# A change to a kernel

A Trainium2 kernel in raw Bass. Each change is traced through the code before it is run; then its result is given, and at the end why.

## The inputs

The reference program's inputs, by name, type and shape:

~~~text
x: float32 [8, 128, 256]
ctx_2048: float32 [8, 128, 256]
mask_SxS2_bc0: bool [128, 128]
mask_BxS2_bk0: bool [8, 128]
g_xattn: float32 [1]
g_ffn: float32 [1]
L0_xattn_Wq: float32 [256, 256]
L0_xattn_bq: float32 [256]
L0_xattn_Wk: float32 [64, 256]
L0_xattn_bk: float32 [64]
L0_xattn_Wv: float32 [64, 256]
L0_xattn_bv: float32 [64]
L0_xattn_Wo: float32 [256, 256]
L0_xattn_bo: float32 [256]
L0_ffn_router_w: float32 [256, 16]
L0_ffn_gate_w: float32 [16, 256, 96]
L0_ffn_up_w: float32 [16, 256, 96]
L0_ffn_down_w: float32 [16, 96, 256]
~~~

## The kernel

This version passes the check below. Parts that the changes do not touch are left out, as marked.

~~~python
import numpy as np
from contextlib import ExitStack
import concourse.bass as bass
from concourse import mybir
P = 128
NB = 8
L = 128
NT = NB * L
D = 256
DC = D // P
HD = 8
G = 8
R = 4
GH = G // 2
QR = GH * HD
NQ = 2
TH = NT // NQ
TPH = NB // NQ
E = 16
F = 96
EPS = 1e-5
BIG = float(2 ** 100)
SCALE = 1.0 / float(np.sqrt(np.float32(HD)))
VW = 32
KR = 3 * QR + 2 * G
KZ = 3
LEAD = 12
CH = NB * G
FT = E * F // P
UL = 3
WR = 3
GUC = 2 * DC * P
C_ID, C_G, C_IOTA, C_EPS, C_MH, C_E, C_N = 0, 128, 144, 160, 168, 176, 180
# ... lines 34 to 38 left out
ALU = mybir.AluOpType
ACT = mybir.ActivationFunctionType
X = mybir.AxisListType.X
# ... lines 42 to 54 left out
def expert_rows():
    e = np.arange(2 * E)[:, None] % E
    return (np.arange(FT * P)[None, :] // F == e).astype(np.bool_)
def build(nc, x, ctx_in, m_qk, m_pad, g_x, g_f, Wq, bq, Wk, bk, Wv, bv, Wo, bo, Rw, Gw, Uw, Dw, consts, pick, out):
    es = ExitStack()
    with es:
        def sb(name, shape, dt=F32):
            return es.enter_context(nc.sbuf_tensor(name, shape, dt))
        def sem(name):
            return es.enter_context(nc.semaphore(name))
# ... lines 65 to 70 left out
        xn = sb("xn", [P, NB, D])
# ... lines 72 to 74 left out
        NQW, NKW = DC * D, DC * P
        w_t = sb("w_t", [P, FT * P + NT], F32R)
        wq = [w_t[:, i * NQW:(i + 1) * NQW].rearrange("p (c n) -> p c n", c=DC) for i in range(2)]
        wkv = [w_t[:, 2 * NQW + i * NKW:2 * NQW + (i + 1) * NKW].rearrange("p (c n) -> p c n", c=DC) for i in range(2)]
        wo = [sb(f"wo{i}", [P, DC, D], F32R) for i in range(2)]
        rw_n = sb("rw_n", [P, DC, E])
        rw = [sb(f"rw{i}", [P, DC, P], F32R) for i in range(2)]
        xT = [sb(f"xT{i}", [P, DC, NT], F32R) for i in range(2)]
        cT = [sb(f"cT{i}", [P, DC, NT], F32R) for i in range(2)]
        NBC = 2 * R + 3
        bperm = sb("bperm", [NBC, P])
        bias = sb("bias", [P, 16])
        q4 = sb("q4", [P, 2, R, NT], F32R)
        k4 = sb("k4", [P, 2, NT], F32R)
# ... lines 89 to 92 left out
        pad_u = sb("pad_u", [P, NB * L], U8)
        mqk = sb("mqk", [P, L])
        padf = sb("padf", [P, NB * L])
        cmask = sb("cmask", [P, NB, L], BF16)
        bo_b = sb("bo_b", [P, D])
        gate = sb("gate", [P, 2])
        tg = sb("tg", [P, 2])
        stats = sb("stats", [P, NB, 6])
# ... lines 101 to 136 left out
        def gu_view(t, flat):
            return t[:].rearrange(flat)[:, 0:WR * GUC].rearrange("p (s m c f) -> p s m c f", s=WR, m=2, c=DC)
# ... lines 139 to 142 left out
        bank = [es.enter_context(nc.psum_tensor(f"bank{i}", [P, 512], F32)) for i in range(8)]
        d_cst, d_wkv, d_wq, d_wo, d_ctx, d_x, d_b, d_bo, d_mask, d_gate, d_rw, d_pick = (
            sem(n) for n in ("d_cst", "d_wkv", "d_wq", "d_wo", "d_ctx", "d_x", "d_b", "d_bo", "d_mask", "d_gate",
                             "d_rw", "d_pick"))
# ... lines 147 to 149 left out
        pool_init = sem("pool_init")
        pool_step = sem("pool_step")
        mask_ok = sem("mask_ok")
# ... lines 153 to 156 left out
        rstd_ok = sem("rstd_ok")
        xn_ok = sem("xn_ok")
        brow_ok = sem("brow_ok")
        d_q4 = [[sem(f"d_q4_{h}_{r}") for r in range(R)] for h in range(NQ)]
        job_done = sem("job_done")
        job_hi = sem("job_hi")
        job_lo = sem("job_lo")
        q_lo = sem("q_lo")
        k_ok = sem("k_ok")
        v_ok = sem("v_ok")
# ... lines 167 to 174 left out
        masks_f = sem("masks_f")
# ... lines 176 to 187 left out
        fin_ok = sem("fin_ok")
        PHASE_A = [("wkv",), ("c", 0, 0), ("c", 0, 1), ("wq",), ("x", 0, 0), ("x", 0, 1), ("bias",), ("kv", 0),
                   ("q", 0, 0), ("q", 0, 1), ("c", 1, 0), ("c", 1, 1), ("MT", 0)]
        AT_SLOT = {("vn", 0): 0, ("wo",): 8, ("x", 1, 0): 5, ("x", 1, 1): 6,
                   ("kv", 1): 3, ("q", 1, 0): 8, ("q", 1, 1): 11, ("vn", 1): 16}
        NORM_SLOT = {}
        for b in range(NB):
            if b:
# ... lines 196 to 202 left out
        ROUTE = {"SC": (48, 73), "SN": (49, 75), "best": (51, 76), "weights": (53, 77), "CT": (55, 78)}
# ... lines 204 to 206 left out
        ORDER = [(t, h) for h in range(NQ) for t in range(WR)] + [(t, h) for t in range(WR, FT) for h in range(NQ)]
        LASTN = {t: max(n for n, (u, _) in enumerate(ORDER) if u == t) for t in range(FT)}
        UP_SLOT = {0: 64, 1: 66, 2: 70, 3: 74, 4: 76, 5: 78}
        CB_SLOT = {0: 65, 1: 69, 2: 71, 3: 79}
        DOWN_SLOT = {0: 68, 1: 71, 2: 76}
        SLOTS = 82
        for n, s in CB_SLOT.items():
            AT_SLOT["CB", n] = s
        LATER = sorted(AT_SLOT, key=lambda j: AT_SLOT[j])
        LATER += [("CB", n) for n in range(len(CB_SLOT), len(ORDER))]
        JOBS = PHASE_A + LATER
        NA = len(PHASE_A)
        jn = {j: n for n, j in enumerate(JOBS)}
        ALL = (0, 1, 2, 3)
        hn, count = {}, 0
        for j in JOBS:
            if j[0] in ("wkv", "wq", "wo", "c", "x", "kv", "q", "AT", "YT"):
                hn[j] = count
                count += {"q": 4, "kv": 2}.get(j[0], 1)
        ln = {j: n for n, j in enumerate(j for j in JOBS if j[0] not in ("MT", "q", "kv"))}
        def emptied(j):
            if j[0] == "MT":
                return mt_ok, j[1] + 1
            if j[0] == "q":
                return q_lo, R * j[1] + 2 * (j[2] + 1)
            if j[0] == "kv":
                return k_ok, 2 * (j[1] + 1)
            return job_lo, ln[j] + 1
        BANK = {j: 2 + n % 6 if n < NA else 6 + n % 2 for n, j in enumerate(JOBS)}
        def jbank(j):
            return bank[BANK[j]]
        def before(j):
            same = [k for k in JOBS[:jn[j]] if BANK[k] == BANK[j]]
            return same[-1] if same else None
        def issued(s):
            return min(CH, LEAD + s + 1)
        def ahead(s):
            return range(issued(s - 1), issued(s))
        def jobs_at(s):
            return [j for j in LATER if AT_SLOT.get(j) == s]
        def takes_at(s):
            return ([(j, (2, 3)) for j in jobs_at(s - 2) if j[0] == "q"] +
                    [(j, (0, 1) if j[0] == "q" else ALL) for j in jobs_at(s - 1)])
        def toks(t):
            return slice(t * L, (t + 1) * L)
        def half(h):
            return slice(h * TH, (h + 1) * TH)
        def pieces(t):
            out_, at = [], P * t
            while at < P * (t + 1):
                e = at // F
                n = min((e + 1) * F, P * (t + 1)) - at
                out_.append((e, at - e * F, at - e * F + n, at - P * t))
                at += n
            return out_
        block = es.enter_context(nc.Block())
        @block.sync
        def _(sp):
            sp.dma_start(x_sb[:, 0:2, :], x[0:2].rearrange("b p d -> p b d")).then_inc(d_x0, 16)
            sp.dma_start(x_sb[:, 2:TPH, :], x[2:TPH].rearrange("b p d -> p b d")).then_inc(d_x, 16)
            sp.dma_start(c_sb[:, 0:TPH, :], ctx_in[0:TPH].rearrange("b p d -> p b d")).then_inc(d_ctx, 16)
            sp.dma_start(wq_n[:], Wq.rearrange("(o p) d -> p o d", p=P)).then_inc(d_wq, 16)
            for hf in range(2):
                sp.dma_start(bperm[hf * R:(hf + 1) * R, 0:QR].rearrange("r (g d) -> r g d", g=GH),
                             bq.rearrange("(h g r d) -> h r g d", h=2, g=GH, r=R)[hf]).then_inc(d_b, 16)
            sp.dma_start(bperm[2 * R:2 * R + 2, 0:QR], bk.rearrange("(h n) -> h n", h=2)).then_inc(d_b, 16)
            sp.dma_start(bperm[NBC - 1:NBC, :].rearrange("a (u n) -> a u n", u=2),
                         bv.rearrange("(a n) -> a n", a=1).unsqueeze(1).to_broadcast([1, 2, 64])).then_inc(d_b, 16)
            sp.dma_start(gate[:, 0:1], g_x.rearrange("(a n) -> a n", a=1).to_broadcast([P, 1])).then_inc(d_gate, 16)
            sp.dma_start(gate[:, 1:2], g_f.rearrange("(a n) -> a n", a=1).to_broadcast([P, 1])).then_inc(d_gate, 16)
            sp.dma_start(bo_b[:], bo.rearrange("(a n) -> a n", a=1).to_broadcast([P, D])).then_inc(d_bo, 16)
            sp.dma_start(pad_u[:], m_pad.rearrange("(a b) k -> a (b k)", a=1).to_broadcast([P, NB * L])).then_inc(d_mask, 16)
            sp.dma_start(mqk_u[:], m_qk).then_inc(d_mask, 16)
            def copy_queries(h):
                for r in range(R):
                    sp.wait_ge(job_hi, hn["q", h, r // 2] + 2 * (r % 2 + 1))
                    sp.dma_start(q4[2 * QR:3 * QR, :, r, half(h)].bitcast(F32),
                                 q4[0:QR, :, r, half(h)].bitcast(F32)).then_inc(d_q4[h][r], 16)
            sp.wait_ge(d_x, 16)
            sp.dma_start(x_sb[:, TPH:NB, :], x[TPH:NB].rearrange("b p d -> p b d")).then_inc(d_x, 16)
            sp.wait_ge(d_ctx, 16)
            sp.dma_start(c_sb[:, TPH:NB, :], ctx_in[TPH:NB].rearrange("b p d -> p b d")).then_inc(d_ctx, 16)
            sp.dma_start(wo_n[:], Wo.rearrange("(o p) d -> p o d", p=P)).then_inc(d_wo, 16)
            sp.dma_start(rw_n[:], Rw.rearrange("(c p) e -> p c e", p=P)).then_inc(d_rw, 16)
            sp.dma_start(pick_n[:], pick).then_inc(d_pick, 16)
            copy_queries(0)
            sp.wait_ge(job_done, jn["c", 1, 1] + 1)
            sp.wait_ge(mask_ok, 1)
            for t in range(FT):
                if t >= WR:
                    sp.wait_ge(wd_ok, t - WR + 1)
                s = t % WR
                for m, W in enumerate((Gw, Uw)):
                    for e, f0, f1, at in pieces(t):
                        sp.dma_start(raw_gu[:, s, m, :, at:at + f1 - f0],
                                     W[e, :, f0:f1].rearrange("(c p) f -> p c f", p=P)).then_inc(d_raw[s], 16)
                sp.dma_start(raw_d[:, s], Dw.rearrange("e f d -> (e f) d")[t * P:(t + 1) * P]).then_inc(d_raw[s], 16)
                if t == WR - 1:
                    copy_queries(1)
            for y in range(NB // 2):
                sp.wait_ge(fin_ok, y + 1)
                sp.dma_start(out[2 * y:2 * y + 2].rearrange("b p d -> p b d"), x_sb[:, 2 * y:2 * y + 2]).then_inc(d_out, 16)
            sp.wait_ge(d_out, 16 * (NB // 2))
        raw_count = []
        for t in range(FT):
            raw_count.append(16 * (2 * len(pieces(t)) + 1) + (raw_count[t - WR] if t >= WR else 0))
        @block.gpsimd
        def _(pool):
            n_own = [0]
            def step(ins):
                n_own[0] += 1
                ins.then_inc(pool_step, 1)
                pool.wait_ge(pool_step, n_own[0])
            def inverse_deviation(k, t0, n):
                pool.wait_ge(var_ok, k + 1)
                step(pool.tensor_tensor(vare[:, t0:t0 + n], mv[:, t0:t0 + n, 1], cst[:, C_EPS:C_EPS + n], ALU.add))
                pool.tensor_tensor(rstd[:, t0:t0 + n], vare[:, t0:t0 + n], cst[:, C_MH:C_MH + n],
                                   ALU.pow).then_inc(rstd_ok, 1)
# ... lines 325 to 328 left out
            inverse_deviation(0, 0, TPH)
            pool.wait_ge(pool_init, 2)
            pool.memset(vz[:, :, :, HD:HD + 1], 1.0)
            pool.memset(mt[:].bitcast(F32), 0.0)
            pool.tensor_copy(ident_b[:], ident).then_inc(pool_init, 1)
            def separate_keys(b):
                if b >= KZ:
                    pool.wait_ge(st_done, G * (b - KZ + 1))
                s = b % KZ
                for hf in range(2):
                    if b == 0:
                        pool.wait_ge(k_ok, hf + 1)
                    g = slice(GH * hf, GH * (hf + 1))
                    ins = pool.tensor_tensor(
                        kz[0:KR, s, g],
                        k4[0:KR, hf, toks(b)].bitcast(F32).unsqueeze(1).to_broadcast([KR, GH, L]),
                        cst[0:KR, C_G + GH * hf:C_G + GH * (hf + 1)].unsqueeze(2).to_broadcast([KR, GH, L]), ALU.mult)
                    ins.then_inc(kz_ok, 1)
            pool.wait_ge(masks_f, 2)
            pool.tensor_tensor(cmask[:], padf[:].rearrange("p (b k) -> p b k", b=NB),
                               mqk[:].unsqueeze(1).to_broadcast([P, NB, L]), ALU.add).then_inc(mask_ok, 1)
            separate_keys(0)
            separate_keys(1)
            separate_keys(2)
            inverse_deviation(1, TPH, TPH)
            pool.wait_ge(tg_ok, 1)
            pool.wait_ge(d_bo, 16)
            step(pool.tensor_tensor(bo_b[:], bo_b[:], tg[:, 0:1].to_broadcast([P, D]), ALU.mult))
            pool.wait_ge(d_x, 32)
            pool.tensor_tensor(xb_sb[:], x_sb[:], bo_b[:].unsqueeze(1).to_broadcast([P, NB, D]), ALU.add).then_inc(xb_ok, 1)
            def split_weights(t):
                s = t % WR
                pool.wait_ge(d_raw[s], raw_count[t])
                if t == 0:
                    pool.wait_ge(job_done, jn["kv", 1] + 1)
                gu = raw_gu[:, s]
                if t >= WR:
                    pool.wait_ge(u_done, LASTN[t - WR] + 1)
                step(pool.tensor_tensor(w_gu[0][:, s], gu, zero[:].unsqueeze(2).unsqueeze(3).to_broadcast([P, 2, DC, P]), ALU.add))
# ... lines 368 to 395 left out
        def _(sc):
            sc.dma_start(cst[:], consts).then_inc(d_cst, 16)
            sc.dma_start(wkv_n[0:64, :], Wk).then_inc(d_wkv, 16)
            sc.dma_start(wkv_n[64:128, :], Wv).then_inc(d_wkv, 16)
            def high(j, parts=ALL):
                sc.wait_ge(job_done, jn[j] + 1)
                ps, k = jbank(j), j[0]
                if k == "wkv":
                    ins = nc.scalar.copy(wkv[0], ps[:, 0:NKW].rearrange("p (c n) -> p c n", c=DC))
                elif k == "wq":
                    for c in range(DC):
                        ins = nc.scalar.copy(wq[0][:, c].rearrange("p (r g d) -> p r g d", r=R, g=G),
                                             ps[:, c * D:(c + 1) * D].rearrange("p (g r d) -> p r g d", g=G, r=R))
                elif k == "wo":
                    ins = nc.scalar.copy(wo[0][:], ps[:].rearrange("p (c n) -> p c n", c=DC))
                elif k in ("c", "x"):
                    ins = nc.scalar.copy((cT if k == "c" else xT)[0][:, j[2], half(j[1])], ps[:])
                elif k == "kv":
                    if j[1] == 0:
                        sc.wait_ge(pool_init, 1)
                    for hf in range(2):
                        ins = nc.scalar.activation(k4[0:QR, hf, half(j[1])], ps[QR * hf:QR * (hf + 1), :],
                                                   ACT.Identity, bias=bias[QR * hf:QR * (hf + 1), 2 * R + hf:2 * R + hf + 1])
                        if hf == 0:
                            ins.then_inc(job_hi, 1)
                elif k == "q":
                    for i in parts:
                        hf, r, src = i % 2, 2 * j[2] + i // 2, QR * i
                        ins = nc.scalar.activation(q4[0:QR, hf, r, half(j[1])], ps[src:src + QR, :], ACT.Identity,
                                                   bias=bias[src:src + QR, hf * R + r:hf * R + r + 1])
                        if i != parts[-1]:
                            ins.then_inc(job_hi, 1)
                elif k == "MT":
                    rows = slice(3 * QR, KR)
                    src = ps[rows, :].rearrange("p (r q) -> p r q", r=R)
                    nc.scalar.copy(q4[rows, 0, :, toks(j[1])], src)
                    nc.scalar.copy(q4[rows, 1, :, toks(j[1])], src).then_inc(mt_ok, 1)
                    return
                elif k == "AT":
                    if j[1]:
                        sc.wait_ge(job_done, jn["WO", j[1] - 1] + 1)
                    ins = nc.scalar.copy(aT[0][:], ps[:, 0:D].rearrange("p (c q) -> p c q", c=DC))
                elif k == "YT":
                    ins = nc.scalar.copy(xT[0][:, :, toks(j[1])], ps[:, 0:D].rearrange("p (c q) -> p c q", c=DC))
                ins.then_inc(job_hi, 1)
            def take_values(h):
                nc.scalar.activation(vT[64:128, half(h)], jbank(("kv", h))[64:128, :], ACT.Identity,
                                     bias=bias[64:128, NBC - 1:NBC]).then_inc(v_ok, 1)
            for j in PHASE_A:
                if j == ("kv", 0):
                    sc.wait_ge(d_gate, 32)
                    nc.scalar.activation(tg[:], gate[:], ACT.Tanh).then_inc(tg_ok, 1)
                    sc.wait_ge(*emptied(("bias",)))
                if j in hn:
                    high(j)
                if j == ("q", 0, 1):
                    take_values(0)
            high(("MT", 0))
            def copy_o(b, hf):
                sc.wait_ge(pv_done, 2 * b + hf + 1)
                if b:
                    sc.wait_ge(job_done, jn["TO", b - 1, hf] + 1)
                nc.scalar.copy(o_sb[:, hf], bank[4 + hf][:]).then_inc(o_ok, 1)
            def silu(n):
                sc.wait_ge(g_done, n + 1)
                if n >= 2:
                    sc.wait_ge(u_free, n - 1)
                nc.scalar.activation(act_g[:, n % 2], bank[0][:], ACT.Silu).then_inc(a_ok, 1)
            for s in range(SLOTS):
                for j, parts in takes_at(s):
                    if j in hn or j[0] == "MT":
                        high(j, parts)
                    if j == ("kv", 1):
                        take_values(1)
                if s < CH:
                    b, i = s // G, s % G
                    sc.wait_ge(st_done, s + 1)
                    if b and i % 4 == 0:
                        sc.wait_ge(pv_done, 2 * (b - 1) + i // 4 + 1)
                    nc.scalar.activation(pT[:, i // 4, i % 4, :], bank[2 + s % 2][:], ACT.Exp,
                                         scale=SCALE).then_inc(p_done, 1)
# ... lines 477 to 486 left out
        def _(ve):
            n_own = [0]
            def own(ins):
                n_own[0] += 1
                return ins.then_inc(vec, 1)
            def settle():
                ve.wait_ge(vec, n_own[0])
            def statistics(t0, n):
                for t in range(t0, t0 + n):
                    own(nc.vector.bn_stats(stats[:, t], x_sb[:, t]))
                settle()
                for t in range(t0, t0 + n):
                    ins = nc.vector.bn_aggr(mv[:, t], stats[:, t])
                ins.then_inc(var_ok, 1)
            def normalise(k, t0, n):
                ve.wait_ge(rstd_ok, k + 1)
                for t in range(t0, t0 + n):
                    ins = nc.vector.tensor_scalar(xn[:, t], x_sb[:, t], mv[:, t, 0:1], rstd[:, t:t + 1],
                                                  ALU.subtract, ALU.mult)
                ins.then_inc(xn_ok, 1)
            def minus(dst, ps, hi):
                return nc.vector.tensor_tensor(dst, ps, hi.bitcast(F32), ALU.subtract)
            def minus_biased(dst, ps, col, hi):
                return nc.vector.scalar_tensor_tensor(dst, ps, col, hi.bitcast(F32), ALU.add, ALU.subtract)
            def take(j, parts=ALL):
                ps, k = jbank(j), j[0]
                ve.wait_ge(job_done, jn[j] + 1)
                if j in hn and k not in ("q", "kv"):
                    ve.wait_ge(job_hi, hn[j] + 1)
                if k == "bias":
                    ins = nc.vector.tensor_copy(bias[:, 0:NBC], ps[:, 0:NBC])
# ... lines 518 to 529 left out
                elif k == "kv":
                    s = half(j[1])
                    for hf in range(2):
                        ve.wait_ge(job_hi, hn[j] + hf + 1)
                        nc.vector.tensor_copy(k4[QR:2 * QR, hf, s], k4[0:QR, hf, s].bitcast(F32))
                        minus_biased(k4[2 * QR:3 * QR, hf, s], ps[QR * hf:QR * (hf + 1), :],
                                     bias[0:QR, 2 * R + hf:2 * R + hf + 1], k4[0:QR, hf, s]).then_inc(k_ok, 1)
                    return
                elif k == "vn":
                    ve.wait_ge(pool_init, 3)
                    ins = nc.vector.tensor_copy(vz[:, j[1] * TPH:(j[1] + 1) * TPH, :, 0:HD],
                                                ps[:, 0:TPH * 64].rearrange("p (b g d) -> p b g d", b=TPH, g=G))
                elif k == "q":
                    for i in parts:
                        ve.wait_ge(job_hi, hn[j] + i + 1)
                        hf, r, src = i % 2, 2 * j[2] + i // 2, QR * i
                        ins = minus_biased(q4[QR:2 * QR, hf, r, half(j[1])], ps[src:src + QR, :],
                                           bias[0:QR, hf * R + r:hf * R + r + 1], q4[0:QR, hf, r, half(j[1])])
                        if hf:
                            ins.then_inc(q_lo, 1)
                    return
                elif k == "TO":
                    _, b, hf = j
                    v = ps[:].rearrange("p (r j c) -> p r j c", r=R, c=VW)
                    if b:
                        ve.wait_ge(*emptied(("TO", b - 1, hf)))
                        ve.wait_ge(job_done, jn["AT", b - 1] + 1)
                    own(nc.vector.reciprocal(rden[:, hf], v[:, :, :, HD]))
                    settle()
# ... lines 559 to 593 left out
            take(("c", 0, 0))
            take(("c", 0, 1))
            take(("wq",))
            ve.wait_ge(d_b, 64)
            nc.vector.tensor_copy(bperm[0:2 * R + 2, QR:P].rearrange("p (u n) -> p u n", n=QR),
                                  bperm[0:2 * R + 2, 0:QR].unsqueeze(1).to_broadcast([2 * R + 2, P // QR - 1, QR])).then_inc(brow_ok, 1)
            take(("x", 0, 0))
            take(("x", 0, 1))
            ve.wait_ge(d_mask, 32)
            nc.vector.tensor_scalar(mqk[:], mqk_u[:], -BIG, None, ALU.mult).then_inc(masks_f, 1)
            nc.vector.tensor_scalar(padf[:], pad_u[:], -BIG, None, ALU.mult).then_inc(masks_f, 1)
            take(("bias",))
            take(("kv", 0))
            take(("q", 0, 0))
            def row_max(n):
                r, hf = n % G // 2, n % 2
                ve.wait_ge(s_done, n + 1)
                if n >= G:
                    ve.wait_ge(m_parts, n // G)
                nc.vector.tensor_reduce(mneg[:, r, 4 * hf:4 * hf + 4], bank[n % 2][:].rearrange("p (g k) -> p g k", g=4),
                                        X, ALU.max, negate=True).then_inc(max_ok, 1)
            def max_parts(b):
                ve.wait_ge(max_ok, G * (b + 1))
                if b:
                    ve.wait_ge(job_done, jn["MT", b - 1] + 1)
                else:
                    ve.wait_ge(pool_init, 3)
                own(nc.vector.tensor_copy(mt[:, :, 3 * QR:3 * QR + G], mneg[:]))
                settle()
                nc.vector.tensor_tensor(mt[:, :, 3 * QR + G:KR], mneg[:], mt[:, :, 3 * QR:3 * QR + G].bitcast(F32), ALU.subtract).then_inc(m_parts, 1)
# ... lines 624 to 658 left out
            def gated(n):
                ve.wait_ge(a_ok, n + 1)
                ve.wait_ge(u_done, n + 1)
                if n == 0:
                    ve.wait_ge(pv_done, 2 * NB)
                if n >= UL:
                    ve.wait_ge(job_lo, ln["CB", n - UL] + 1)
                nc.vector.tensor_tensor(h_su[:, n % UL], act_g[:, n % 2], bank[1][:], ALU.mult).then_inc(u_free, 1)
            def weigh(n):
                j = ("CB", n)
                ve.wait_ge(u_free, n + 1)
                ve.wait_ge(job_done, jn[j] + 1)
                if n:
                    ve.wait_ge(h_ok, n)
                nc.vector.tensor_tensor(h_all, h_su[:, n % UL], jbank(j)[:], ALU.mult).then_inc(job_lo, 1)
                ve.wait_ge(*emptied(j))
                if n >= 2:
                    ve.wait_ge(y_done, 2 * (n - 1))
                own(nc.vector.tensor_copy(hh[:, n % 2], h_all))
                settle()
                nc.vector.tensor_tensor(hl[:, n % 2], h_all, hh[:, n % 2].bitcast(F32), ALU.subtract).then_inc(h_ok, 1)
            take(("q", 0, 1), (0, 1))
            for n in range(G):
                row_max(n)
                if n == 1:
                    take(("q", 0, 1), (2, 3))
            max_parts(0)
            for n in range(G, LEAD):
                row_max(n)
            take(("c", 1, 0))
            take(("c", 1, 1))
            ve.wait_ge(d_x, 32)
            for s in range(SLOTS):
                if s == 0:
                    statistics(TPH, TPH)
                if s == 20:
                    ve.wait_ge(pool_init, 4)
                    ve.wait_ge(d_rw, 16)
                    own(nc.vector.tensor_copy(rw[0][:, :, 0:E], rw_n[:]))
                    settle()
                    nc.vector.tensor_tensor(rw[1][:, :, 0:E], rw_n[:], rw[0][:, :, 0:E].bitcast(F32), ALU.subtract).then_inc(rw_ok, 1)
                for j, parts in takes_at(s):
                    if j[0] == "CB":
                        weigh(j[1])
                    elif j[0] != "MT":
                        take(j, parts)
                for n in ahead(s):
                    row_max(n)
                    if n % G == G - 1:
                        max_parts(n // G)
                if s == 2:
                    normalise(1, TPH, TPH)
                for b in range(NB):
                    if s == NORM_SLOT[b]:
                        normalise(NQ + b, b, 1)
                for h in range(NQ):
                    if s == ROUTE["best"][h]:
                        best_two(h)
# ... lines 717 to 732 left out
        def _(pe):
            def mm(dst, a, b, start, stop):
                return nc.tensor.matmul(dst, a, b, start=start, stop=stop, skip_group_check=True)
            def three(dst, st, mv_, chunks, first=True):
                terms = [(st[0], mv_[0]), (st[0], mv_[1]), (st[1], mv_[0])]
                last = None
                for c in range(chunks):
                    for k, (a, b) in enumerate(terms):
                        last = mm(dst, a(c), b(c), first and c == 0 and k == 0, c == chunks - 1 and k == 2)
                return last
            def job(j):
# ... lines 744 to 820 left out
                elif k == "CB":
# ... lines 822 to 824 left out
                    ins = mm(ps[:], pick_r[:, t * P:(t + 1) * P], cwT[:, half(h)], True, True)
                ins.then_inc(job_done, 1)
            for j in PHASE_A[:NA - 1]:
                job(j)
            def scores_q(n):
                b, r, hf = n // G, n % G // 2, n % 2
                if n >= 2:
                    pe.wait_ge(max_ok, n - 1)
                if n % G < 2:
                    pe.wait_ge(kz_ok, 2 * b + hf + 1)
                if b % TPH == 0 and hf == 0:
                    pe.wait_ge(q_lo, R * (b // TPH) + r + 1)
                    pe.wait_ge(d_q4[b // TPH][r], 16)
                s, g4, ps = b % KZ, slice(4 * hf, 4 * hf + 4), bank[n % 2]
                mm(ps[:], q4[0:3 * QR, hf, r, toks(b)], kz[0:3 * QR, s, g4].rearrange("p g k -> p (g k)"), True, False)
                mm(ps[:], ident_b[:], cmask[:, b].unsqueeze(1).to_broadcast([P, 4, L]), False, True).then_inc(s_done, 1)
            def scores_k(n):
                b, g = n // G, n % G
                if n >= 2:
                    pe.wait_ge(p_done, n - 1)
                if g == 0:
                    pe.wait_ge(*emptied(("MT", b)))
                s, ps = b % KZ, bank[2 + n % 2][:].rearrange("p (r q) -> p r q", r=R)
                mm(ps, cmask[:, b], ident_b[:].unsqueeze(1).to_broadcast([P, R, L]), True, False)
                mm(ps, kz[0:KR, s, g], q4[0:KR, g // GH, :, toks(b)], False, True).then_inc(st_done, 1)
            def weigh_values(b, hf):
                pe.wait_ge(p_done, G * b + 4 * hf + 4)
                if b:
                    pe.wait_ge(o_ok, 2 * (b - 1) + hf + 1)
                for j in range(4):
                    ins = mm(bank[4 + hf][VW * j:VW * (j + 1), :], vz[:, b, 4 * hf + j], pT[:, hf, j], True, True)
                ins.then_inc(pv_done, 1)
            def up(n):
                t, h = ORDER[n]
                s = t % WR
                pe.wait_ge(w_ok, t + 1)
                pe.wait_ge(*emptied(("YT", (h + 1) * TPH - 1)))
                if n == 0:
                    pe.wait_ge(max_ok, CH)
                for m, done, free in ((0, g_done, a_ok), (1, u_done, u_free)):
                    if n:
                        pe.wait_ge(free, n)
                    three(bank[m][:], [lambda c, i=i: w_gu[i][:, s, m, c] for i in range(2)],
                          [lambda c, i=i: xT[i][:, c, half(h)] for i in range(2)], DC).then_inc(done, 1)
            def down(n):
# ... lines 870 to 873 left out
                if n == 0:
                    pe.wait_ge(p_done, CH)
                    pe.wait_ge(o_ok, 2 * NB)
                for u in range(TPH):
# ... lines 878 to 880 left out
                    if u % 2:
                        ins.then_inc(y_done, 1)
            pe.wait_ge(mask_ok, 1)
            pe.wait_ge(pool_init, 3)
            for n in range(LEAD):
                scores_q(n)
            job(("MT", 0))
            for s in range(SLOTS):
# ... lines 889 to 910 left out
_INS = ['x', 'ctx_2048', 'mask_SxS2_bc0', 'mask_BxS2_bk0', 'g_xattn', 'g_ffn', 'L0_xattn_Wq', 'L0_xattn_bq',
        'L0_xattn_Wk', 'L0_xattn_bk', 'L0_xattn_Wv', 'L0_xattn_bv', 'L0_xattn_Wo', 'L0_xattn_bo',
        'L0_ffn_router_w', 'L0_ffn_gate_w', 'L0_ffn_up_w', 'L0_ffn_down_w']
def kernel(**inputs):
# ... lines 915 to 918 left out
    for name in _INS:
        a = np.ascontiguousarray(inputs[name])
        arrays[f"in_{name}"] = a
        args.append(nc.dram_tensor(f"in_{name}", a.shape, mybir.dt.from_np(a.dtype), kind="ExternalInput").ap())
    c = shape_constants()
    arrays["shape_constants"] = c
    args.append(nc.dram_tensor("shape_constants", c.shape, F32, kind="ExternalInput").ap())
    c = expert_rows()
    arrays["expert_rows"] = c
    args.append(nc.dram_tensor("expert_rows", c.shape, U8, kind="ExternalInput").ap())
    args.append(nc.dram_tensor("out_0", (NB, L, D), F32, kind="ExternalOutput").ap())
# ... lines 930 to 933 left out
~~~

## The check

Each version is built for the chip and then run in the instruction-level simulator with its race detector on. The run must end, and the outputs must be finite and agree with the reference within bounds. A version can fail by a data race, a semaphore race, a deadlock, NaN or inf, wrong values, a read of memory that it has not written, or a refusal by the build. The simulator fills memory that was never written with NaN and refuses most reads of bytes that still belong to an earlier tile.

## Change 1, to the kernel above

~~~diff
--- before.py
+++ after.py
@@ -25,6 +25,7 @@
 KR = 3 * QR + 2 * G
 KZ = 3
 LEAD = 12
+RAMP = (8, 9, 11, 13, 15, 17, 19)
 CH = NB * G
 FT = E * F // P
 UL = 3
@@ -81,7 +82,7 @@
         rw = [sb(f"rw{i}", [P, DC, P], F32R) for i in range(2)]
         xT = [sb(f"xT{i}", [P, DC, NT], F32R) for i in range(2)]
         cT = [sb(f"cT{i}", [P, DC, NT], F32R) for i in range(2)]
-        NBC = 2 * R + 3
+        NBC = 2 * R + 5
         bperm = sb("bperm", [NBC, P])
         bias = sb("bias", [P, 16])
         q4 = sb("q4", [P, 2, R, NT], F32R)
@@ -94,6 +95,9 @@
         mqk = sb("mqk", [P, L])
         padf = sb("padf", [P, NB * L])
         cmask = sb("cmask", [P, NB, L], BF16)
+        qc_lo = sb("qc_lo", [P, DC, TH], F32R)
+        qc_hi = [xn[:, 0:TPH].bitcast(F32R).rearrange("p b d -> p (b d)").rearrange("p (c n) -> p c n", c=DC),
+                 cT[0][:].rearrange("p c n -> p (c n)")[:, 0:DC * TH].rearrange("p (c n) -> p c n", c=DC)]
         bo_b = sb("bo_b", [P, D])
         gate = sb("gate", [P, 2])
         tg = sb("tg", [P, 2])
@@ -157,7 +161,12 @@
         rstd_ok = sem("rstd_ok")
         xn_ok = sem("xn_ok")
         brow_ok = sem("brow_ok")
-        d_q4 = [[sem(f"d_q4_{h}_{r}") for r in range(R)] for h in range(NQ)]
+        d_qn = [sem(f"d_qn{r}") for r in range(R)]
+        d_qc = [sem(f"d_qc{h}") for h in range(NQ)]
+        near_hi = sem("near_hi")
+        far_hi = sem("far_hi")
+        k_near = sem("k_near")
+        q_near = sem("q_near")
         job_done = sem("job_done")
         job_hi = sem("job_hi")
         job_lo = sem("job_lo")
@@ -188,8 +197,8 @@
         fin_ok = sem("fin_ok")
         PHASE_A = [("wkv",), ("c", 0, 0), ("c", 0, 1), ("wq",), ("x", 0, 0), ("x", 0, 1), ("bias",), ("kv", 0),
                    ("q", 0, 0), ("q", 0, 1), ("c", 1, 0), ("c", 1, 1), ("MT", 0)]
-        AT_SLOT = {("vn", 0): 0, ("wo",): 8, ("x", 1, 0): 5, ("x", 1, 1): 6,
-                   ("kv", 1): 3, ("q", 1, 0): 8, ("q", 1, 1): 11, ("vn", 1): 16}
+        AT_SLOT = {("vn", 0): 0, ("wo",): 8, ("x", 1, 0): 6, ("x", 1, 1): 7,
+                   ("kv", 1): 3, ("q", 1, 0): 9, ("q", 1, 1): 11, ("vn", 1): 16}
         NORM_SLOT = {}
         for b in range(NB):
             if b:
@@ -217,18 +226,17 @@
         JOBS = PHASE_A + LATER
         NA = len(PHASE_A)
         jn = {j: n for n, j in enumerate(JOBS)}
-        ALL = (0, 1, 2, 3)
         hn, count = {}, 0
         for j in JOBS:
-            if j[0] in ("wkv", "wq", "wo", "c", "x", "kv", "q", "AT", "YT"):
+            if j[0] in ("wkv", "wq", "wo", "c", "x", "AT", "YT") or j[0] in ("kv", "q") and j[1]:
                 hn[j] = count
-                count += {"q": 4, "kv": 2}.get(j[0], 1)
+                count += {"kv": 2}.get(j[0], 1)
         ln = {j: n for n, j in enumerate(j for j in JOBS if j[0] not in ("MT", "q", "kv"))}
         def emptied(j):
             if j[0] == "MT":
                 return mt_ok, j[1] + 1
             if j[0] == "q":
-                return q_lo, R * j[1] + 2 * (j[2] + 1)
+                return q_lo, DC * j[1] + j[2] + 1
             if j[0] == "kv":
                 return k_ok, 2 * (j[1] + 1)
             return job_lo, ln[j] + 1
@@ -239,18 +247,20 @@
             same = [k for k in JOBS[:jn[j]] if BANK[k] == BANK[j]]
             return same[-1] if same else None
         def issued(s):
-            return min(CH, LEAD + s + 1)
+            if s < 0:
+                return G
+            return RAMP[s] if s < len(RAMP) else min(CH, LEAD + s + 1)
         def ahead(s):
             return range(issued(s - 1), issued(s))
         def jobs_at(s):
             return [j for j in LATER if AT_SLOT.get(j) == s]
         def takes_at(s):
-            return ([(j, (2, 3)) for j in jobs_at(s - 2) if j[0] == "q"] +
-                    [(j, (0, 1) if j[0] == "q" else ALL) for j in jobs_at(s - 1)])
+            return jobs_at(s - 1)
         def toks(t):
             return slice(t * L, (t + 1) * L)
         def half(h):
             return slice(h * TH, (h + 1) * TH)
+        NEAR, FAR = slice(0, L), slice(L, TH)
         def pieces(t):
             out_, at = [], P * t
             while at < P * (t + 1):
@@ -270,18 +280,33 @@
                 sp.dma_start(bperm[hf * R:(hf + 1) * R, 0:QR].rearrange("r (g d) -> r g d", g=GH),
                              bq.rearrange("(h g r d) -> h r g d", h=2, g=GH, r=R)[hf]).then_inc(d_b, 16)
             sp.dma_start(bperm[2 * R:2 * R + 2, 0:QR], bk.rearrange("(h n) -> h n", h=2)).then_inc(d_b, 16)
-            sp.dma_start(bperm[NBC - 1:NBC, :].rearrange("a (u n) -> a u n", u=2),
+            for c in range(DC):
+                for i in range(2):
+                    sp.dma_start(bperm[2 * R + 3 + c:2 * R + 4 + c, 2 * i * QR:2 * (i + 1) * QR].rearrange("a (h g d) -> a h g d", h=2, g=GH),
+                                 bq.rearrange("(a h g r d) -> a h g r d", a=1, h=2, g=GH, r=R)[:, :, :, 2 * c + i]).then_inc(d_b, 16)
+            sp.dma_start(bperm[2 * R + 2:2 * R + 3, :].rearrange("a (u n) -> a u n", u=2),
                          bv.rearrange("(a n) -> a n", a=1).unsqueeze(1).to_broadcast([1, 2, 64])).then_inc(d_b, 16)
             sp.dma_start(gate[:, 0:1], g_x.rearrange("(a n) -> a n", a=1).to_broadcast([P, 1])).then_inc(d_gate, 16)
             sp.dma_start(gate[:, 1:2], g_f.rearrange("(a n) -> a n", a=1).to_broadcast([P, 1])).then_inc(d_gate, 16)
             sp.dma_start(bo_b[:], bo.rearrange("(a n) -> a n", a=1).to_broadcast([P, D])).then_inc(d_bo, 16)
             sp.dma_start(pad_u[:], m_pad.rearrange("(a b) k -> a (b k)", a=1).to_broadcast([P, NB * L])).then_inc(d_mask, 16)
             sp.dma_start(mqk_u[:], m_qk).then_inc(d_mask, 16)
-            def copy_queries(h):
-                for r in range(R):
-                    sp.wait_ge(job_hi, hn["q", h, r // 2] + 2 * (r % 2 + 1))
-                    sp.dma_start(q4[2 * QR:3 * QR, :, r, half(h)].bitcast(F32),
-                                 q4[0:QR, :, r, half(h)].bitcast(F32)).then_inc(d_q4[h][r], 16)
+            def copy_near(r):
+                sp.wait_ge(near_hi, 2 + 2 * (r + 1))
+                sp.dma_start(q4[2 * QR:3 * QR, :, r, NEAR].bitcast(F32), q4[0:QR, :, r, NEAR].bitcast(F32)).then_inc(d_qn[r], 16)
+            def spread_queries(h):
+                at = FAR if h == 0 else slice(0, TH)
+                to = slice(h * TH + at.start, h * TH + at.stop)
+                if h == 0:
+                    sp.wait_ge(far_hi, 2 + DC)
+                else:
+                    sp.wait_ge(job_hi, hn["q", 1, DC - 1] + 1)
+                for k, qc in ((0, qc_hi[h]), (2, qc_hi[h]), (1, qc_lo[:])):
+                    if k == 1:
+                        sp.wait_ge(*emptied(("q", h, DC - 1)))
+                    for i in range(4):
+                        sp.dma_start(q4[k * QR:(k + 1) * QR, i % 2, i // 2::2, to].bitcast(F32),
+                                     qc[i * QR:(i + 1) * QR, :, at].bitcast(F32)).then_inc(d_qc[h], 16)
             sp.wait_ge(d_x, 16)
             sp.dma_start(x_sb[:, TPH:NB, :], x[TPH:NB].rearrange("b p d -> p b d")).then_inc(d_x, 16)
             sp.wait_ge(d_ctx, 16)
@@ -289,9 +314,11 @@
             sp.dma_start(wo_n[:], Wo.rearrange("(o p) d -> p o d", p=P)).then_inc(d_wo, 16)
             sp.dma_start(rw_n[:], Rw.rearrange("(c p) e -> p c e", p=P)).then_inc(d_rw, 16)
             sp.dma_start(pick_n[:], pick).then_inc(d_pick, 16)
-            copy_queries(0)
+            for r in range(R):
+                copy_near(r)
+            spread_queries(0)
             sp.wait_ge(job_done, jn["c", 1, 1] + 1)
-            sp.wait_ge(mask_ok, 1)
+            sp.wait_ge(mask_ok, 2)
             for t in range(FT):
                 if t >= WR:
                     sp.wait_ge(wd_ok, t - WR + 1)
@@ -302,7 +329,7 @@
                                      W[e, :, f0:f1].rearrange("(c p) f -> p c f", p=P)).then_inc(d_raw[s], 16)
                 sp.dma_start(raw_d[:, s], Dw.rearrange("e f d -> (e f) d")[t * P:(t + 1) * P]).then_inc(d_raw[s], 16)
                 if t == WR - 1:
-                    copy_queries(1)
+                    spread_queries(1)
             for y in range(NB // 2):
                 sp.wait_ge(fin_ok, y + 1)
                 sp.dma_start(out[2 * y:2 * y + 2].rearrange("b p d -> p b d"), x_sb[:, 2 * y:2 * y + 2]).then_inc(d_out, 16)
@@ -336,8 +363,8 @@
                     pool.wait_ge(st_done, G * (b - KZ + 1))
                 s = b % KZ
                 for hf in range(2):
-                    if b == 0:
-                        pool.wait_ge(k_ok, hf + 1)
+                    if b < 2:
+                        pool.wait_ge(k_near if b == 0 else k_ok, hf + 1)
                     g = slice(GH * hf, GH * (hf + 1))
                     ins = pool.tensor_tensor(
                         kz[0:KR, s, g],
@@ -345,9 +372,11 @@
                         cst[0:KR, C_G + GH * hf:C_G + GH * (hf + 1)].unsqueeze(2).to_broadcast([KR, GH, L]), ALU.mult)
                     ins.then_inc(kz_ok, 1)
             pool.wait_ge(masks_f, 2)
-            pool.tensor_tensor(cmask[:], padf[:].rearrange("p (b k) -> p b k", b=NB),
-                               mqk[:].unsqueeze(1).to_broadcast([P, NB, L]), ALU.add).then_inc(mask_ok, 1)
+            pool.tensor_tensor(cmask[:, 0], padf[:, 0:L], mqk[:], ALU.add).then_inc(mask_ok, 1)
             separate_keys(0)
+            step(pool.tensor_scalar(padf[:, L:NB * L], pad_u[:, L:NB * L], -BIG, None, ALU.mult))
+            pool.tensor_tensor(cmask[:, 1:NB], padf[:, L:NB * L].rearrange("p (b k) -> p b k", b=NB - 1),
+                               mqk[:].unsqueeze(1).to_broadcast([P, NB - 1, L]), ALU.add).then_inc(mask_ok, 1)
             separate_keys(1)
             separate_keys(2)
             inverse_deviation(1, TPH, TPH)
@@ -361,6 +390,7 @@
                 pool.wait_ge(d_raw[s], raw_count[t])
                 if t == 0:
                     pool.wait_ge(job_done, jn["kv", 1] + 1)
+                    pool.wait_ge(d_qc[1], 16 * 3 * 4)
                 gu = raw_gu[:, s]
                 if t >= WR:
                     pool.wait_ge(u_done, LASTN[t - WR] + 1)
@@ -397,7 +427,7 @@
             sc.dma_start(cst[:], consts).then_inc(d_cst, 16)
             sc.dma_start(wkv_n[0:64, :], Wk).then_inc(d_wkv, 16)
             sc.dma_start(wkv_n[64:128, :], Wv).then_inc(d_wkv, 16)
-            def high(j, parts=ALL):
+            def high(j):
                 sc.wait_ge(job_done, jn[j] + 1)
                 ps, k = jbank(j), j[0]
                 if k == "wkv":
@@ -411,20 +441,14 @@
                 elif k in ("c", "x"):
                     ins = nc.scalar.copy((cT if k == "c" else xT)[0][:, j[2], half(j[1])], ps[:])
                 elif k == "kv":
-                    if j[1] == 0:
-                        sc.wait_ge(pool_init, 1)
                     for hf in range(2):
                         ins = nc.scalar.activation(k4[0:QR, hf, half(j[1])], ps[QR * hf:QR * (hf + 1), :],
                                                    ACT.Identity, bias=bias[QR * hf:QR * (hf + 1), 2 * R + hf:2 * R + hf + 1])
                         if hf == 0:
                             ins.then_inc(job_hi, 1)
                 elif k == "q":
-                    for i in parts:
-                        hf, r, src = i % 2, 2 * j[2] + i // 2, QR * i
-                        ins = nc.scalar.activation(q4[0:QR, hf, r, half(j[1])], ps[src:src + QR, :], ACT.Identity,
-                                                   bias=bias[src:src + QR, hf * R + r:hf * R + r + 1])
-                        if i != parts[-1]:
-                            ins.then_inc(job_hi, 1)
+                    ins = nc.scalar.activation(qc_hi[1][:, j[2]], ps[:], ACT.Identity,
+                                               bias=bias[:, 2 * R + 3 + j[2]:2 * R + 4 + j[2]])
                 elif k == "MT":
                     rows = slice(3 * QR, KR)
                     src = ps[rows, :].rearrange("p (r q) -> p r q", r=R)
@@ -438,18 +462,36 @@
                 elif k == "YT":
                     ins = nc.scalar.copy(xT[0][:, :, toks(j[1])], ps[:, 0:D].rearrange("p (c q) -> p c q", c=DC))
                 ins.then_inc(job_hi, 1)
+            def keys_high(at, done):
+                for hf in range(2):
+                    nc.scalar.activation(k4[0:QR, hf, at], jbank(("kv", 0))[QR * hf:QR * (hf + 1), at],
+                                         ACT.Identity, bias=bias[QR * hf:QR * (hf + 1), 2 * R + hf:2 * R + hf + 1]).then_inc(done, 1)
+            def queries_near_high(c):
+                sc.wait_ge(job_done, jn["q", 0, c] + 1)
+                for i in range(4):
+                    hf, r, src = i % 2, 2 * c + i // 2, QR * i
+                    nc.scalar.activation(q4[0:QR, hf, r, NEAR], jbank(("q", 0, c))[src:src + QR, NEAR], ACT.Identity,
+                                         bias=bias[src:src + QR, hf * R + r:hf * R + r + 1]).then_inc(near_hi, 1)
             def take_values(h):
                 nc.scalar.activation(vT[64:128, half(h)], jbank(("kv", h))[64:128, :], ACT.Identity,
-                                     bias=bias[64:128, NBC - 1:NBC]).then_inc(v_ok, 1)
+                                     bias=bias[64:128, 2 * R + 2:2 * R + 3]).then_inc(v_ok, 1)
             for j in PHASE_A:
                 if j == ("kv", 0):
                     sc.wait_ge(d_gate, 32)
                     nc.scalar.activation(tg[:], gate[:], ACT.Tanh).then_inc(tg_ok, 1)
                     sc.wait_ge(*emptied(("bias",)))
+                    sc.wait_ge(pool_init, 1)
+                    sc.wait_ge(job_done, jn[j] + 1)
+                    keys_high(NEAR, near_hi)
+                    for c in range(DC):
+                        queries_near_high(c)
+                    keys_high(FAR, far_hi)
+                    for c in range(DC):
+                        nc.scalar.activation(qc_hi[0][:, c, FAR], jbank(("q", 0, c))[:, FAR], ACT.Identity,
+                                             bias=bias[:, 2 * R + 3 + c:2 * R + 4 + c]).then_inc(far_hi, 1)
+                    take_values(0)
                 if j in hn:
                     high(j)
-                if j == ("q", 0, 1):
-                    take_values(0)
             high(("MT", 0))
             def copy_o(b, hf):
                 sc.wait_ge(pv_done, 2 * b + hf + 1)
@@ -462,9 +504,9 @@
                     sc.wait_ge(u_free, n - 1)
                 nc.scalar.activation(act_g[:, n % 2], bank[0][:], ACT.Silu).then_inc(a_ok, 1)
             for s in range(SLOTS):
-                for j, parts in takes_at(s):
+                for j in takes_at(s):
                     if j in hn or j[0] == "MT":
-                        high(j, parts)
+                        high(j)
                     if j == ("kv", 1):
                         take_values(1)
                 if s < CH:
@@ -508,7 +550,24 @@
                 return nc.vector.tensor_tensor(dst, ps, hi.bitcast(F32), ALU.subtract)
             def minus_biased(dst, ps, col, hi):
                 return nc.vector.scalar_tensor_tensor(dst, ps, col, hi.bitcast(F32), ALU.add, ALU.subtract)
-            def take(j, parts=ALL):
+            def keys_low(at, hi, n, done):
+                for hf in range(2):
+                    ve.wait_ge(hi, n + hf + 1)
+                    nc.vector.tensor_copy(k4[QR:2 * QR, hf, at], k4[0:QR, hf, at].bitcast(F32))
+                    minus_biased(k4[2 * QR:3 * QR, hf, at], jbank(("kv", 0))[QR * hf:QR * (hf + 1), at],
+                                 bias[0:QR, 2 * R + hf:2 * R + hf + 1], k4[0:QR, hf, at]).then_inc(done, 1)
+            def queries_near_low(c, parts):
+                for i in parts:
+                    ve.wait_ge(near_hi, 2 + 4 * c + i + 1)
+                    hf, r, src = i % 2, 2 * c + i // 2, QR * i
+                    ins = minus_biased(q4[QR:2 * QR, hf, r, NEAR], jbank(("q", 0, c))[src:src + QR, NEAR],
+                                       bias[0:QR, hf * R + r:hf * R + r + 1], q4[0:QR, hf, r, NEAR])
+                    if hf:
+                        ins.then_inc(q_near, 1)
+            def queries_low(h, c, at):
+                minus_biased(qc_lo[:, c, at], jbank(("q", h, c))[:, at], bias[:, 2 * R + 3 + c:2 * R + 4 + c],
+                             qc_hi[h][:, c, at]).then_inc(q_lo, 1)
+            def take(j):
                 ps, k = jbank(j), j[0]
                 ve.wait_ge(job_done, jn[j] + 1)
                 if j in hn and k not in ("q", "kv"):
@@ -540,13 +599,9 @@
                     ins = nc.vector.tensor_copy(vz[:, j[1] * TPH:(j[1] + 1) * TPH, :, 0:HD],
                                                 ps[:, 0:TPH * 64].rearrange("p (b g d) -> p b g d", b=TPH, g=G))
                 elif k == "q":
-                    for i in parts:
-                        ve.wait_ge(job_hi, hn[j] + i + 1)
-                        hf, r, src = i % 2, 2 * j[2] + i // 2, QR * i
-                        ins = minus_biased(q4[QR:2 * QR, hf, r, half(j[1])], ps[src:src + QR, :],
-                                           bias[0:QR, hf * R + r:hf * R + r + 1], q4[0:QR, hf, r, half(j[1])])
-                        if hf:
-                            ins.then_inc(q_lo, 1)
+                    ve.wait_ge(job_hi, hn[j] + 1)
+                    ve.wait_ge(d_qc[0], 16 * 3 * 4)
+                    queries_low(1, j[2], slice(0, TH))
                     return
                 elif k == "TO":
                     _, b, hf = j
@@ -594,17 +649,18 @@
             take(("c", 0, 0))
             take(("c", 0, 1))
             take(("wq",))
-            ve.wait_ge(d_b, 64)
+            ve.wait_ge(d_b, 128)
             nc.vector.tensor_copy(bperm[0:2 * R + 2, QR:P].rearrange("p (u n) -> p u n", n=QR),
                                   bperm[0:2 * R + 2, 0:QR].unsqueeze(1).to_broadcast([2 * R + 2, P // QR - 1, QR])).then_inc(brow_ok, 1)
             take(("x", 0, 0))
             take(("x", 0, 1))
             ve.wait_ge(d_mask, 32)
             nc.vector.tensor_scalar(mqk[:], mqk_u[:], -BIG, None, ALU.mult).then_inc(masks_f, 1)
-            nc.vector.tensor_scalar(padf[:], pad_u[:], -BIG, None, ALU.mult).then_inc(masks_f, 1)
+            nc.vector.tensor_scalar(padf[:, 0:L], pad_u[:, 0:L], -BIG, None, ALU.mult).then_inc(masks_f, 1)
             take(("bias",))
-            take(("kv", 0))
-            take(("q", 0, 0))
+            ve.wait_ge(pool_init, 1)
+            keys_low(NEAR, near_hi, 0, k_near)
+            queries_near_low(0, (0, 1, 2, 3))
             def row_max(n):
                 r, hf = n % G // 2, n % 2
                 ve.wait_ge(s_done, n + 1)
@@ -677,14 +733,18 @@
                 own(nc.vector.tensor_copy(hh[:, n % 2], h_all))
                 settle()
                 nc.vector.tensor_tensor(hl[:, n % 2], h_all, hh[:, n % 2].bitcast(F32), ALU.subtract).then_inc(h_ok, 1)
-            take(("q", 0, 1), (0, 1))
             for n in range(G):
                 row_max(n)
-                if n == 1:
-                    take(("q", 0, 1), (2, 3))
+                if n == 0:
+                    queries_near_low(1, (0, 1))
+                if n == 2:
+                    queries_near_low(1, (2, 3))
+                if n == 3:
+                    for c in range(DC):
+                        ve.wait_ge(far_hi, 2 + c + 1)
+                        queries_low(0, c, FAR)
             max_parts(0)
-            for n in range(G, LEAD):
-                row_max(n)
+            keys_low(FAR, far_hi, 0, k_ok)
             take(("c", 1, 0))
             take(("c", 1, 1))
             ve.wait_ge(d_x, 32)
@@ -697,11 +757,11 @@
                     own(nc.vector.tensor_copy(rw[0][:, :, 0:E], rw_n[:]))
                     settle()
                     nc.vector.tensor_tensor(rw[1][:, :, 0:E], rw_n[:], rw[0][:, :, 0:E].bitcast(F32), ALU.subtract).then_inc(rw_ok, 1)
-                for j, parts in takes_at(s):
+                for j in takes_at(s):
                     if j[0] == "CB":
                         weigh(j[1])
                     elif j[0] != "MT":
-                        take(j, parts)
+                        take(j)
                 for n in ahead(s):
                     row_max(n)
                     if n % G == G - 1:
@@ -710,6 +770,8 @@
                     normalise(1, TPH, TPH)
                 for b in range(NB):
                     if s == NORM_SLOT[b]:
+                        if b == 0:
+                            ve.wait_ge(d_qc[0], 16 * 3 * 4)
                         normalise(NQ + b, b, 1)
                 for h in range(NQ):
                     if s == ROUTE["best"][h]:
@@ -832,9 +894,13 @@
                     pe.wait_ge(max_ok, n - 1)
                 if n % G < 2:
                     pe.wait_ge(kz_ok, 2 * b + hf + 1)
-                if b % TPH == 0 and hf == 0:
-                    pe.wait_ge(q_lo, R * (b // TPH) + r + 1)
-                    pe.wait_ge(d_q4[b // TPH][r], 16)
+                if b == 0 and hf == 0:
+                    pe.wait_ge(q_near, r + 1)
+                    pe.wait_ge(d_qn[r], 16)
+                if n == G:
+                    pe.wait_ge(mask_ok, 2)
+                if n in (G, TPH * G):
+                    pe.wait_ge(d_qc[b // TPH], 16 * 3 * 4)
                 s, g4, ps = b % KZ, slice(4 * hf, 4 * hf + 4), bank[n % 2]
                 mm(ps[:], q4[0:3 * QR, hf, r, toks(b)], kz[0:3 * QR, s, g4].rearrange("p g k -> p (g k)"), True, False)
                 mm(ps[:], ident_b[:], cmask[:, b].unsqueeze(1).to_broadcast([P, 4, L]), False, True).then_inc(s_done, 1)
@@ -882,7 +948,7 @@
                         ins.then_inc(y_done, 1)
             pe.wait_ge(mask_ok, 1)
             pe.wait_ge(pool_init, 3)
-            for n in range(LEAD):
+            for n in range(G):
                 scores_q(n)
             job(("MT", 0))
             for s in range(SLOTS):
~~~

### Trace

1. Diff in order.
   - `RAMP` is added. `NBC` goes 11→13 (`bperm` rows, `bias` columns).
   - New `qc_lo`. `qc_hi[0]` views `xn[:, 0:4]`, `qc_hi[1]` views `cT[0]`.
   - `d_q4` (8 semaphores) goes; ten arrive: `d_qn`×4, `d_qc`×2, `near_hi`, `far_hi`, `k_near`, `q_near`.
   - Slots: x(1,*) to 6 and 7, q(1,0) to 9. `hn` drops kv 0 and q 0, and a q job counts 1.
   - `emptied("q")`, `issued` and `takes_at` change.
   - SP: four more bias DMAs, `copy_near`, `spread_queries`, `mask_ok` 2.
   - Pool: `k_near`, split `cmask`, and a `d_qc[1]` wait in `split_weights(0)`.
   - ScalarE and VectorE: kv 0 and q 0 are split into `NEAR` (block 0) and `FAR` columns.
   - VectorE: `d_b` 128, row_max order, `normalise` wait. PE: waits in `scores_q`, first loop `G`.

2. Bias rows. DMAs on `d_b`: 2 (bq) + 1 (bk) + 4 (new) + 1 (bv) = 8, so 128 matches. Row 11+c, column 64i+32h+8g+d, holds bq[h,g,2c+i,d]. PSUM block j uses hf=j%2 and r=2c+j//2; with j=2i+h these agree. bv sits in row 10 and `take_values` reads column 10. The replicate copy touches rows 0–9 only. Thirteen columns fit `bias` [P,16]. The bias job itself is left out.

3. Spread. `q4[kQR:(k+1)QR, i%2, i//2::2, to]` takes r=i//2 and i//2+2 from c=0,1: [32,2,384] on both sides for h=0, [32,2,512] for h=1. Groups 0 and 2 get high and group 1 low, against keys high, high, low: the same three products as before. Twelve DMAs give 192 = `16 * 3 * 4`.

4. Does `qc_hi[0]` overwrite live `xn`? x(0,*) transposes read it; ScalarE writes after `job_done` of q(0,c), later on PE, whose matmuls complete in order. `normalise(1)` writes `xn[:,4:8]`, which is disjoint. The later `normalise(NQ+0)` waits `d_qc[0]` 192, so the DMA readers are finished.

5. Does `qc_hi[1]` overwrite live `cT[0]`? It covers chunk 0, all 1024 columns. kv(1) at slot 3 is the last PE reader and q(1,0) at slot 9 follows it. The split into `w_gu[0]` waits `d_qc[1]` 192. `qc_lo` reuse waits `d_qc[0]` 192.

6. `job_hi`. PHASE_A now increments for wkv, c00, c01, wq, x00, x01, c10, c11: `hn` 0..7. Later kv(1) adds 2 and each q(1,*) adds 1. ScalarE takes jobs in JOBS order because `takes_at` is plain `jobs_at(s-1)`. Counts agree.

7. First scores.
   - near_hi: keys 1,2, then queries 3..10. `copy_near(r)` waits 4,6,8,10, and `queries_near_low` waits 2+4c+i+1.
   - q_near is 2 before row_max(0), 3 after it, 4 after row_max(2). scores_q(0,2,4,6) need 1,2,3,4. scores_q(4) can start once max_ok is 3. No cycle.
   - far_hi reaches 2 by keys, then 3 and 4. VectorE waits 3 and 4 after row_max(3), and ScalarE needs nothing from VectorE in between.

8. Block 1. scores_q(8) waits `mask_ok` 2, `d_qc[0]` and kz_ok 3. `separate_keys(1)` waits k_ok 1 and 2, which `keys_low(FAR)` gives after `max_parts(0)`. The pool sequence is cmask 0, `separate_keys(0)`, padf via `step`, cmask 1..7: each needs only masks_f or k_near. `pad_u` was covered by VectorE's `d_mask` wait before masks_f. GpSimd touches SBUF only. `issued`: slot 0→8, 1→9, 2→11, 6→19, 7→20, with no gap or repeat. n=32 falls in slot 20, after q(1,1) is taken at slot 12.

9. Does scores_k(1) overwrite bank 3 before `keys_low(FAR)` and `take_values(0)` read it? BANK of kv 0 is 2+7%6=3. ScalarE: `mt_ok` comes after `take_values(0)`. VectorE: vn(0) is job 13 on bank 7, whose predecessor is c(1,1); its `job_lo` comes after `keys_low(FAR)`. vn(0) is in slot 0 and scores_k(1) in slot 1, if the hidden `job` waits on `emptied(before(j))` as the helpers indicate. Banks 4 and 5 are emptied before `max_parts(0)`, which MT 0 reads.

10. Concurrent PSUM reads. ScalarE's `keys_high(FAR)` reads bank 3 quadrants 0 and 1 with nothing holding it behind VectorE's `keys_low(NEAR)`. The far query read of bank 5 is likewise unordered against `queries_near_low(1, ...)`. The columns differ and both sides only read. The Trainium skill's PSUM page says two engines on one bank and quadrant at once raise a collision on the chip, reads included. In the old code ScalarE and VectorE used different quadrants or were ordered. This is a real chip hazard. No data dependence is broken, since neither side writes. Whether the simulator's detector counts a pair of reads is not shown, so this stays open.

11. MT 1. row_max(15) moves from slot 3 to slot 5 (`RAMP[5]`=17 gives n=15 and 16). The slot of ("MT", 1) is in left-out lines. A slot of 4 or less would deadlock; 5 with scores issued first, or 6 and 7, would not. This cannot be settled.

12. SP and pool cycle. `spread_queries(1)` follows raw tiles 0..2, which wait on nothing later. It needs q_lo 4, taken at slot 12 before row_max(24). The `d_qc[1]` wait in `split_weights(0)` cannot be met before then. Block 3 keys are first needed by scores_q(24) in slot 12, and PE has issued q(1,1) in slot 11. No cycle.

13. Space and semaphores. `qc_lo` adds 4 KiB per partition and semaphores grow by two. The total cannot be formed.

14. Weighing. Values, counts and buffer reuse close. Open are the read/read bank overlap of step 10 (possible B) and the hidden MT slot (possible D). The riskiest new write is `qc_hi[0]` over `xn`, closed by `sc.wait_ge(job_done, jn["q", 0, c] + 1)` and the `d_qc[0]` wait before `normalise`. A pass is forecast with moderate confidence.

Verdict before the run: it passes the check (chance of passing: 58 in 100).

### Result

The version failed with a data race.

~~~text
PsumBankConflict: PSUM bank conflict (core 0): Activation READ(bank3) and the earlier DVE READ(bank3) both use PSUM bank 3, partitions 0-31, and nothing orders them: the earlier instruction is DVE instruction #25 and engine Activation is only synchronized with DVE instructions through #23.
Prior Instruction I-820 : DVE TensorScalarPtr out=[dt.float32r@k4_set+131072:[[2048, 32], [1, 128]]] in=[dt.float32@bank3_set:[[512, 32], [1, 128]], dt.float32@bias_set+8:[[16, 32], [1, 1]], dt.float32@k4_set:[[2048, 32], [1, 128]]] op0=AluOpType.add reverse0=False op1=AluOpType.subtract reverse1=False apply_transpose=False is_tensor_scalar_addr=False is_scalar_tensor_tensor=True is_tensor_tensor_scan=False negate_second_output=False  update:S[k_near]++1
Current Instruction I-429 : ACT Activation out=[dt.float32r@k4_set+128:[[2048, 32], [1, 384]]] in=[dt.float32@bank3_set+128:[[512, 32], [1, 384]], dt.float32@bias_set+8:[[16, 32], [1, 1]], 1, 0] func=ActivationFunctionType.Identity  update:S[far_hi]++1
~~~

## Trying a fix

Step 10 found this fault: I-429 is `keys_high(FAR, far_hi)`, I-820 is DVE #25 of `keys_low(NEAR, ...)`, both on bank 3, and Activation knows DVE only through #23. ScalarE must wait `k_near` 2 there, and `q_near` 2 and 4 before the far query reads.

~~~diff
--- before.py
+++ after.py
@@ -486,6 +486,8 @@
                     for c in range(DC):
                         queries_near_high(c)
+                    sc.wait_ge(k_near, 2)
                     keys_high(FAR, far_hi)
                     for c in range(DC):
+                        sc.wait_ge(q_near, 2 * (c + 1))
                         nc.scalar.activation(qc_hi[0][:, c, FAR], jbank(("q", 0, c))[:, FAR], ACT.Identity,
                                              bias=bias[:, 2 * R + 3 + c:2 * R + 4 + c]).then_inc(far_hi, 1)
~~~

The waits put each far ScalarE read behind VectorE's near reads of that bank. `q_near` 4 comes after `row_max(2)`, which needs near values alone, and VectorE first waits for `far_hi` 3 after `row_max(3)`, so no cycle arises. No semaphore or space is added. The slot of `("MT", 1)`, in left-out lines, could still hide a deadlock, and a second bank conflict is possible; passing is more likely. Chance of passing: 80 in 100.

The patched version passed the check.

The pass confirms that the added waits order the reported bank 3 pair and close no wait cycle; the patched version was not run on a chip. It cures the fault and keeps the near/far split. It gives up the overlap of each far high read with VectorE's near reads of the same bank, and holds `take_values(0)`, which reads other quadrants, behind `q_near` 4. The `q_near` hunk rests on the code, since no run tested it alone.

## Why change 1 failed

The rule is in the message and in the Trainium skill's PSUM page: two engines on one bank and quadrant at once collide, reads and disjoint columns included. Before the change ScalarE read each quadrant of these jobs once, and where VectorE read it too, it did so after that read's `job_hi` increment. On a chip, reads that overlap in time mostly return wrong data, and the run completes with status 1004. No version was run on a chip.

The trace in hindsight. Step 10 found the exact pair and then left it open: "Whether the simulator's detector counts a pair of reads is not shown". The check's list names data races without saying whether a pair of PSUM reads counts, but the PSUM page cited in that step counts reads against reads, and the result reports such a pair as a data race. The missing order was certain from the printed lines, so step 14 should have ranked B first.

Step 10 was also short by one bank. It named bank 5 only, but c=0 sits in bank 4 (2 + 8 % 6), and its `FAR` read is equally unordered against `queries_near_low(0, (0, 1, 2, 3))`.

Step 11's possible deadlock did not come about: the patched version keeps the same `RAMP`, leaves the MT slots alone, and passes. The counts of steps 6 and 7 hold on recount.

To carry over. When a PSUM evacuation shared by ScalarE and VectorE is split by columns, check order in both directions for each bank and quadrant, including the second read by the first engine against the other engine's earlier read. Disjoint columns and read-only access do not excuse a missing wait.
